# A change to a kernel

A Trainium2 kernel in raw Bass. Each change is traced through the code before it is run; then its result is given, and at the end why.

## The inputs

From the reference program:

~~~python
kernel_name = 'mk_vit_tower_d1_tok_img768_r4_dd4955'
~~~

The reference program's inputs, by name, type and shape:

~~~text
x: float32 [64, 3, 112, 112]
L0_tok_ln_gamma: float32 [3840]
L0_tok_ln_beta: float32 [3840]
L0_tok_W: float32 [3840, 192]
L0_tok_b: float32 [192]
L0_attn_w_attn: float32 [192, 576]
L0_attn_b_attn: float32 [576]
L0_attn_w_proj: float32 [192, 192]
L0_attn_b_proj: float32 [192]
L0_ffn_Ws: float32 [192, 8]
L0_ffn_bs: float32 [8]
L0_ffn_W1: float32 [8, 192, 768]
L0_ffn_b1: float32 [8, 768]
L0_ffn_W2: float32 [8, 768, 192]
L0_ffn_b2: float32 [8, 192]
~~~

## The kernel

This version passes the check below. Parts that the changes do not touch are left out, as marked.

~~~python
from collections import namedtuple
from contextlib import ExitStack
import concourse.bass as bass
from concourse import mybir
from concourse.alu_op_type import AluOpType as ALU
F32 = mybir.dt.float32
BF16 = mybir.dt.bfloat16
I32 = mybir.dt.int32
U32 = mybir.dt.uint32
ACT = mybir.ActivationFunctionType
AX = mybir.AxisListType.X
IMAGES, CH, SIDE, PATCH = 64, 3, 112, 16
GRID = SIDE // PATCH
SEQ = GRID * GRID
TOKENS = IMAGES * SEQ
DIM = 192
HALF = DIM // 2
HEADS, DH = 12, 16
HEAD_PAIRS = HEADS // 2
GROUPS = (slice(0, 4), slice(4, HEADS))
SMALL, LARGE = 4 * DH, 8 * DH
EXPERTS, FFN = 8, 768
SHIFTS = 5
PATCH_DIM = PATCH * PATCH * SHIFTS * CH
LN_EPS = 1e-5
# ... lines 26 to 32 stand in the diff
MULTIPLICITIES = (5, 4, 3, 1)
TILE = 128
TILES = (TOKENS + EXPERTS * (TILE - 1)) // TILE
FT = FFN // 128
FH = FT // 2
ROW = 2 * DIM
VALUES = 5
INDEX, PROB = slice(0, 2), slice(2, 5)
SKIP = 8192
Step = namedtuple("Step", "n half par quad ring")
def window():
# ... lines 44 to 51 left out
    for m in MULTIPLICITIES:
# ... lines 53 to 55 left out
        rows = -(-len(mine) // CHUNKS)
        multiplicity += [m] * rows
        base += rows
    return place, multiplicity
WINDOW, MULTIPLICITY = window()
KROWS = len(MULTIPLICITY)
_at = 0
def _columns(n):
    global _at
    _at += n
    return slice(_at - n, _at)
# ... lines 67 to 69 left out
C_HEADS = (_columns(4), _columns(8))
# ... lines 71 to 79 left out
C_WIDTH = _at
def at_least(eng, sem, value):
    if not isinstance(value, int) or value > 0:
        eng.wait_ge(sem, value)
def fixed_steps(i, count):
    def at(k):
        n = i + k
        return Step(n, n // 2, n % 2, n // 4, n % 4) if 0 <= n < count else None
    return at
def moving_steps(j, u):
    def at(k):
        c = 5 + u + k
        return Step(j * 4 + c, j * 2 + c // 2, c % 2, j + c // 4, c % 4)
    return at
def blocks_loop(eng, body):
    trips = (BLOCKS - 8) // 4
    for i in range(-3, 5):
        body(fixed_steps(i, BLOCKS))
# ... lines 98 to 100 left out
    for i in range(5 + 4 * trips, BLOCKS - 1):
        body(fixed_steps(i, BLOCKS))
def pairs_loop(eng, body, block_body, blocks_first=False):
    for i in range(-1, 5):
        steps = [(body, fixed_steps(i, PAIRS))]
        if 0 <= i < 4:
            steps.insert(0 if blocks_first else 1, (block_body, fixed_steps(BLOCKS - 1 + i, BLOCKS)))
        for step, at in steps:
            step(at)
# ... lines 110 to 122 left out
def build(nc, consts, xcol, wtok, gamma, beta, tok_b, wqkv, wproj, wrouter, w1, w2, b2, out):
    assert PAIRS % 4 == 0 and TILES % 4 == 0
    with ExitStack() as ctx:
        def sb(name, shape, dt=F32):
            return ctx.enter_context(nc.sbuf_tensor(name, shape, dt))
        def bank(name):
            return ctx.enter_context(nc.psum_tensor(name, [128, 512], F32))
# ... lines 130 to 134 left out
        cst = sb("cst", [128, C_WIDTH])
        ident = cst[:, C_IDENT]
# ... lines 137 to 143 left out
        wqkv_sb = sb("wqkv_sb", [HALF + 1, 2, 3 * DIM])
        wproj_sb = sb("wproj_sb", [HALF + 1, 2, DIM])
        wrouter_sb = sb("wrouter_sb", [HALF + 1, 2, EXPERTS])
# ... lines 147 to 153 left out
        sqr = [sb(f"sqr{i}", [KROWS, 128]) for i in range(2)]
        c0_half = sb("c0_half", [128, DIM])
        tok_st = sb("tok_st", [128, 2])
        tok_m2 = sb("tok_m2", [128, 1])
        tok_var = sb("tok_var", [128, 1])
        tok_rs = sb("tok_rs", [128, 1])
        hb = [sb(f"hb{i}", [128, DIM]) for i in range(2)]
        bn1, mv1, ve1, rs1 = (sb(n, [128, k]) for n, k in (("bn1", 6), ("mv1", 2), ("ve1", 1), ("rs1", 1)))
        bn2, mv2, ve2, rs2 = (sb(n, [128, k]) for n, k in (("bn2", 6), ("mv2", 2), ("ve2", 1), ("rs2", 1)))
        xn = [sb(f"xn{i}", [128, DIM]) for i in range(2)]
# ... lines 164 to 171 stand in the diff
        ss = sb("ss", [128, HEADS, SEQ])
# ... lines 173 to 189 stand in the diff
        r_den = sb("r_den", [128, PAIRS])
        r_prob = sb("r_prob", [128, PAIRS])
        r_eq = sb("r_eq", [128, PAIRS, EXPERTS])
        r_w = sb("r_w", [128, PAIRS, EXPERTS])
        r_wm = sb("r_wm", [128, PAIRS])
        r_ohb = sb("r_ohb", [128, PAIRS, EXPERTS], BF16)
        before_b = sb("before_b", [128, 128], BF16)
        valid_b = sb("valid_b", [128, 128], BF16)
        iota_b = sb("iota_b", [128, 128], BF16)
        one1 = sb("one1", [128, EXPERTS * PAIRS])
# ... lines 200 to 233 left out
        w1s = [x_mem[0:HALF + 1, 2 * i:2 * i + 2].rearrange("k a f -> k (a f)")[:, 0:2 * FFN]
               .rearrange("k (a f) -> k a f", a=2) for i in range(2)]
        g = [sb(f"g{i}", [128, ROW]) for i in range(4)]
        gT = sb("gT", [HALF + 1, 2, 128])
# ... lines 238 to 252 left out
        xp_done = sem("xp_done")
        sq_done, sqr_done, tok_mm = sem("sq_done"), sem("sqr_done"), sem("tok_mm")
        st_done, m2_done, var_done, tok_rstd, hb_done = (
            sem("st_done"), sem("m2_done"), sem("var_done"), sem("tok_rstd"), sem("hb_done"))
        bn1_done, mv1_done, ve1_done, rs1_done, xn_done = (
            sem("bn1_done"), sem("mv1_done"), sem("ve1_done"), sem("rs1_done"), sem("xn_done"))
        t1_mm, xnT_done, qk_mm, v_mm, qk_sb, km_done, v_sb = (
            sem("t1_mm"), sem("xnT_done"), sem("qk_mm"), sem("v_mm"), sem("qk_sb"), sem("km_done"), sem("v_sb"))
        s_mm, smax, ssub, p_done, pt_mm, pt_sb = (
            sem("s_mm"), sem("smax"), sem("ssub"), sem("p_done"), sem("pt_mm"), sem("pt_sb"))
        pv_mm, rden_done, o_done, t2_mm, oT_done, pj_mm = (
            sem("pv_mm"), sem("rden_done"), sem("o_done"), sem("t2_mm"), sem("oT_done"), sem("pj_mm"))
# ... lines 265 to 267 left out
        t3_mm, x2T_done, lg_mm, lg_done = sem("t3_mm"), sem("x2T_done"), sem("lg_mm"), sem("lg_done")
# ... lines 269 to 271 left out
        index_ready, index_placed = sem("index_ready"), sem("index_placed")
        prob_ready, prob_placed, prob_read = sem("prob_ready"), sem("prob_placed"), sem("prob_read")
        eid_done, idx_done = sem("eid_done"), sem("idx_done")
        w1_in = [sem(f"w1_in{i}") for i in range(2)]
        g_in = [sem(f"g_in{i}") for i in range(4)]
        gt_mm, gT_done, up_mm, gelu_done, down_mm = (
            sem("gt_mm"), sem("gT_done"), sem("up_mm"), sem("gelu_done"), sem("down_mm"))
        yb_done, res_done = sem("yb_done"), sem("res_done")
        g_at_done, s_at_done = sem("g_at_done"), sem("s_at_done")
        res_out = [sem(f"res_out{i}") for i in range(2)]
# ... lines 282 to 287 stand in the diff
            for n in range(0, PAIRS, 8):
                for v in range(values.start, values.stop):
                    ins = eng.tensor_tensor(tile_v[:, n:n + 8, v, :], tile_oh[:, n:n + 8, :],
                                            vals[:, n:n + 8, v].unsqueeze(2).to_broadcast([128, 8, TILES]), ALU.mult)
                ins.then_inc(ready, 1)
        block = ctx.enter_context(nc.Block())
        @block.sync
        def _(sp):
            for c in range(CHUNKS):
                sp.dma_start(wt_in[:, c], wtok[:, c]).then_inc(wt_in_sem[c], 16)
            def load_x(b):
                at_least(sp, tok_mm, b.n - 3)
                at_least(sp, sq_done, b.n - 3)
                src = xcol[bass.ds(b.n, 1)].rearrange("a k c t -> (a k) c t")
                sp.dma_start(xt[b.ring][:], src).then_inc(x_in[b.ring], 16)
            def store_embedding(b):
                sp.wait_ge(hb_done, b.n + 1)
                rows = LAST_ROWS if isinstance(b.n, int) and b.n == BLOCKS - 1 else 128
                sp.dma_start(h0_dram[bass.ds(b.n * 128, rows), :], hb[b.par][0:rows, :]).then_inc(hb_out[b.par], 16)
# ... lines 307 to 312 left out
            def load_second_layer(p):
                if isinstance(p.n, int) and p.n == 0:
                    sp.wait_ge(c0_half_mm, 1)
                    sp.wait_ge(centred, CHUNKS)
                    sp.dma_start(b2_sb[:], b2.unsqueeze(0).to_broadcast([128, EXPERTS, DIM])).then_inc(w2_in, 16)
                width = EXPERTS * FT * DIM // PAIRS
                part = bass.ds(p.n * width, width)
                sp.dma_start(w2_sb[:].rearrange("k e f d -> k (e f d)")[:, part],
                             w2.rearrange("k e f d -> k (e f d)")[:, part]).then_inc(w2_in, 16)
            def load_embedding(p):
                if isinstance(p.n, int) and p.n == 0:
                    for i in range(2):
                        sp.wait_ge(hb_out[i], 16 * ((BLOCKS + 1 - i) // 2))
                at_least(sp, h1_done, p.n - 3)
                for a in range(2):
                    sp.dma_start(h0[p.ring][a * SLOT:a * SLOT + SEQ, :],
                                 h0_dram[bass.ds(p.n * PAIR_TOKENS + a * SEQ, SEQ), :]).then_inc(h0_in[p.ring], 16)
            def store_rows(p):
                sp.wait_ge(xn2_done, p.n + 1)
                for a in range(2):
                    sp.dma_start(rows_dram[bass.ds(p.n * PAIR_TOKENS + a * SEQ, SEQ), :],
                                 row[p.par][a * SLOT:a * SLOT + SEQ, :]).then_inc(row_out[p.par], 16)
            def body(pair):
                if p := pair(-1):
                    load_embedding(p)
                if p := pair(0):
                    load_second_layer(p)
                if p := pair(-3):
# ... lines 341 to 343 left out
            def tile_body(tile):
                if t := tile(2):
                    at_least(sp, up_mm, 2 * (t.n - 1))
                    e = sp.value_load(eid[0:1, bass.ds(t.n, 1)], min_val=0, max_val=EXPERTS - 1)
                    sp.dma_start(w1s[t.par][:], w1[bass.ds(e, 1)].rearrange("e k c f -> (e k) c f"))\
# ... lines 349 to 354 left out
        def _(pe):
            def sum_beta(first):
                for s in range(SHIFTS):
                    for i in range(2):
                        c = first + i
                        if s == 0:
                            pe.wait_ge(wt_in_sem[c], 16)
                        mm = pe.matmul(c0_ps[i * 64:(i + 1) * 64, 0:DIM],
                                       bet[:, c, s:s + 1].to_broadcast([KROWS, 64]), wt_in[:, c, s, :],
                                       start=(first == 0 and s == 0), stop=(first == CHUNKS - 2 and s == SHIFTS - 1))
                return mm
# ... lines 366 to 368 left out
            for c in range(CHUNKS):
                if c % 2 == 0 and c + 2 < CHUNKS:
                    last = sum_beta(c + 2)
                    if c + 4 == CHUNKS:
                        last.then_inc(c0_half_mm, 1)
                pe.wait_ge(weff_step, 2 * (SHIFTS - 1) * (c // 2 + 1) - 1 + c % 2)
                mm = pe.matmul(c1_ps[:, 0:DIM], ones[0:KROWS, :], weff[:, c, 0:DIM],
                               start=(c == 0), stop=(c == CHUNKS - 1))
            mm.then_inc(c1_mm, 1)
            def fold_beta():
                pe.wait_ge(c0_half_sb, 1)
                pe.wait_ge(consts_in, 16)
                pe.matmul(c0_ps[:, 256:256 + DIM], cst[:, C_PICK].to_broadcast([128, 128]), c0_half[:, :],
                          start=True, stop=False)
                pe.matmul(c0_ps[:, 256:256 + DIM], ones[0:1, :], tokb[:, :], start=False, stop=True).then_inc(c0_mm, 1)
            def tokens(b):
                pe.wait_ge(x_in[b.ring], 16 * (b.quad + 1))
                at_least(pe, hb_done, b.n - 3)
                y = y_ps[b.ring]
                for c in range(CHUNKS):
                    if isinstance(b.n, int) and b.n == 0:
                        pe.wait_ge(centred, c + 1)
                    pe.matmul(y[:, 0:DIM + 1], xt[b.ring][:, c, :], weff[:, c, :],
                              start=(c == 0), stop=(c == CHUNKS - 1))
                pe.wait_ge(sqr_done, b.n + 1)
                pe.matmul(y[:, DIM + 1:DIM + 2], sqr[b.par][:, :], cst[0:KROWS, C_MEAN],
                          start=True, stop=True).then_inc(tok_mm, 1)
            def turn(src, dst, n, ready, done):
                pe.wait_ge(ready, n + 1)
                for k in range(2):
                    mm = pe.transpose(dst[0:HALF, k * 128:(k + 1) * 128],
                                      src[:, k * HALF:(k + 1) * HALF], ident)
                mm.then_inc(done, 1)
            def block_body(block):
                if b := block(0):
                    tokens(b)
                    if isinstance(b.n, int) and b.n == 0:
                        fold_beta()
                if b := block(-3):
                    at_least(pe, xnT_done, b.n)
                    if isinstance(b.n, int) and b.n == BLOCKS - 1:
                        pe.wait_ge(x2T_done, 1)
# ... lines 411 to 444 stand in the diff
                pe.wait_ge(km_done, p.n + 1)
                for gr in range(2):
                    at_least(pe, pt_sb, 2 * p.n - 1 + gr)
# ... lines 448 to 457 stand in the diff
            def turn_probs(p, gr):
                pe.wait_ge(p_done, 2 * p.n + 1 + gr)
                for i in range(heads_of(gr) // 2):
                    h = GROUPS[gr].start + 2 * i
                    mm = pe.transpose(s_ps[gr][:, i * 128:(i + 1) * 128],
                                      pr[:, h:h + 2, :].rearrange("p h t -> p (h t)"), ident)
# ... lines 464 to 476 stand in the diff
                at_least(pe, h1_done, p.n)
                for k in range(2):
                    kr = HALF + 1 - k
                    mm = pe.matmul(pj_ps, oT[0:kr, k, :], wproj_sb[0:kr, k, :],
                                   start=(k == 0), stop=(k == 1))
                mm.then_inc(pj_mm, 1)
            def router(p):
                pe.wait_ge(x2T_done, p.n + 1)
# ... lines 485 to 495 stand in the diff
                if p := pair(-1):
                    scores(p)
                if p := pair(-2):
                    if isinstance(p.n, int) and p.n == 0:
                        pe.wait_ge(hb_done, BLOCKS)
                    at_least(pe, oT_done, p.n)
                    turn(o, t2_ps, p.n, o_done, t2_mm)
                if p := pair(-3):
# ... lines 504 to 509 stand in the diff
                if p := pair(-1):
                    turn_probs(p, 0)
                if p := pair(-2):
                    project(p)
                if p := pair(-1):
                    turn_probs(p, 1)
                if p := pair(-3):
                    router(p)
                if p := pair(-1):
# ... lines 519 to 523 left out
            pe.matmul(s_ps[1][:, 0:PAIRS * EXPERTS], valid_b[:, :], flat, start=True, stop=True)\
                .then_inc(r_sb, 1)
            def place(values, dst, ready, done):
                for n in range(PAIRS):
                    if n % 8 == 0:
                        pe.wait_ge(slots_ready, n // 8 + 1)
                        pe.wait_ge(ready, n // 8 + 1)
                    mm = pe.matmul(dst[:, 0:TILES * (values.stop - values.start)], slot_oh[:, n, :],
                                   tile_v[:, n, values, :].rearrange("p v t -> p (v t)"),
                                   start=(n == 0), stop=(n == PAIRS - 1))
# ... lines 534 to 540 stand in the diff
                at_least(pe, gT_done, t.n)
                for k in range(2):
                    mm = pe.transpose(t3_ps[0:HALF, k * 128:(k + 1) * 128],
                                      g[t.ring][:, k * HALF:(k + 1) * HALF], ident)
                mm.then_inc(gt_mm, 1)
            def up(t):
                pe.wait_ge(gT_done, t.n + 1)
                if isinstance(t.n, int) and t.n == 1:
                    pe.wait_ge(prob_read, 1)
                pe.wait_ge(w1_in[t.par], 16 * (t.half + 1))
                for hb in range(2):
                    at_least(pe, gelu_done, 2 * (t.n - 2) + 1 + hb)
                    for i in range(FH):
                        f = hb * FH + i
                        for k in range(2):
                            kr = HALF + 1 - k
                            mm = pe.matmul(h_ps[t.par][hb][:, i * TILE:(i + 1) * TILE],
                                           w1s[t.par][0:kr, k, f * 128:(f + 1) * 128], gT[0:kr, k, :],
                                           start=(k == 0), stop=(k == 1))
                    mm.then_inc(up_mm, 1)
            def down(t):
                e = pe.value_load(eid[0:1, bass.ds(t.n, 1)], min_val=0, max_val=EXPERTS - 1)
                at_least(pe, yb_done, t.n - 1)
                for f in range(FT):
                    if f % FH == 0:
                        pe.wait_ge(gelu_done, 2 * t.n + 1 + f // FH)
                    mm = pe.matmul(out_ps[t.par][:, 0:DIM], hT[t.par][:, f, :],
                                   w2_sb[:, bass.ds(e, 1), f, :].rearrange("p e d -> p (e d)"),
                                   start=(f == 0), stop=(f == FT - 1))
                mm.then_inc(down_mm, 1)
            def tile_body(tile):
                if t := tile(0):
                    up(t)
                    if isinstance(t.n, int) and t.n == 0:
                        place(PROB, v_ps, prob_ready, prob_placed)
# ... lines 576 to 582 left out
        def _(act):
            act.dma_start(cst[:], consts).then_inc(consts_in, 16)
# ... lines 585 to 592 left out
            act.wait_ge(c0_half_mm, 1)
            act.copy(c0_half[:], c0_ps[:, 0:DIM]).then_inc(c0_half_sb, 1)
            act.dma_start(wqkv_sb[:], wqkv).then_inc(wq_in, 16)
            act.dma_start(wproj_sb[:], wproj).then_inc(wq_in, 16)
            act.dma_start(wrouter_sb[:], wrouter).then_inc(wq_in, 16)
            def square(b):
                act.wait_ge(x_in[b.ring], 16 * (b.quad + 1))
                at_least(act, sqr_done, b.n - 1)
                act.activation(sq[b.par][:], xt[b.ring][:], ACT.Square).then_inc(sq_done, 1)
            def copy_block(b):
# ... lines 603 to 613 stand in the diff
                act.copy(dst[0:HALF, :, :].rearrange("k a t -> k (a t)"), src[0:HALF, 0:256]).then_inc(done, 1)
            def exps(p, gr):
                act.wait_ge(ssub, 2 * p.n + 1 + gr)
                at_least(act, pt_mm, 2 * p.n - 1 + gr)
# ... lines 618 to 627 stand in the diff
                    act.wait_ge(pt_mm, 2 * p.n + 1 + gr)
                    first, pairs = GROUPS[gr].start // 2, heads_of(gr) // 2
                    act.copy(prT[:, first:first + pairs, :].rearrange("p h s -> p (h s)"),
                             s_ps[gr][:, 0:pairs * 128]).then_inc(pt_sb, 1)
            act.wait_ge(init_done, 1)
            def block_body(block):
                if b := block(2):
                    square(b)
                if b := block(-3):
# ... lines 637 to 643 stand in the diff
                if p := pair(-1):
                    exps(p, 0)
                if p := pair(-3):
                    copy_turned(x2T, t3_ps, t3_mm, lg_mm, p.n, x2T_done)
# ... lines 648 to 655 stand in the diff
            def gelus(t):
                h_ps = ((s0_ps, s1_ps), (qk_ps, v_ps))
                at_least(act, down_mm, t.n - 1)
                for hb in range(2):
                    act.wait_ge(up_mm, 2 * t.n + 1 + hb)
                    act.activation(hT[t.par][:, hb * FH:(hb + 1) * FH, :].rearrange("p f t -> p (f t)"),
                                   h_ps[t.par][hb][:, 0:FH * TILE], ACT.Gelu).then_inc(gelu_done, 1)
            def copy_rows(t):
                act.wait_ge(gt_mm, t.n + 1)
                at_least(act, up_mm, 2 * t.n)
                act.copy(gT[0:HALF, :, :].rearrange("k a t -> k (a t)"), t3_ps[0:HALF, 0:256]).then_inc(gT_done, 1)
            def tile_body(tile):
                if t := tile(0):
                    gelus(t)
                if t := tile(1):
                    copy_rows(t)
            tiles_loop(act, tile_body)
        @block.gpsimd
        def _(pool):
            for x in h0:
                x_zero = pool.memset(x[:], 0.0)
            x_zero.then_inc(h0_zero, 1)
# ... lines 678 to 692 stand in the diff
                pool.tensor_tensor(ve[:], mv[:, 1:2], cst[:, C_EPS], ALU.add).then_inc(ve_sem, 1)
                pool.wait_ge(ve_sem, n + 1)
                pool.tensor_tensor(rs[:], ve[:], cst[:, C_POWER], ALU.pow).then_inc(done, 1)
            def token_deviation(p):
                pool.wait_ge(st_done, p.n + 1)
                pool.tensor_tensor(tok_m2[:], tok_st[:, 0:1], tok_st[:, 0:1], ALU.mult).then_inc(m2_done, 1)
                pool.wait_ge(m2_done, p.n + 1)
                pool.tensor_tensor(tok_var[:], tok_st[:, 1:2], tok_m2[:], ALU.subtract).then_inc(var_done, 1)
                pool.wait_ge(var_done, p.n + 1)
                pool.tensor_tensor(tok_rs[:], tok_var[:], cst[:, C_POWER], ALU.pow).then_inc(tok_rstd, 1)
# ... lines 703 to 707 left out
            def body(pair):
                if p := pair(0):
                    mask_k(p)
                if p := pair(-2):
# ... lines 712 to 718 left out
            def gather(t):
                at_least(pool, res_done, t.n - 3)
                apart(pool)
                pool.tensor_copy(g_at[t.ring][:], gather_at[:, bass.ds(t.n, 1)]).then_inc(g_at_done, 1)
                pool.wait_ge(g_at_done, t.n + 1)
                apart(pool)
                pool.indirect_dma_start(g[t.ring][:, :], None, rows_dram[:, :],
                                        bass.IndirectOffsetOnAxis(ap=g_at[t.ring][:, 0:1], axis=0))\
                    .then_inc(g_in[t.ring], 16)
            def scatter(t):
                pool.wait_ge(res_done, t.n + 1)
                at_least(pool, res_out[t.par], t.half * 16)
                apart(pool)
                pool.tensor_copy(s_at[t.par][:], scatter_at[:, bass.ds(t.n, 1)]).then_inc(s_at_done, 1)
                pool.wait_ge(s_at_done, t.n + 1)
                apart(pool)
                pool.indirect_dma_start(out_rows, bass.IndirectOffsetOnAxis(ap=s_at[t.par][:, 0:1], axis=0),
# ... lines 736 to 745 left out
        def _(dve):
            dve.memset(ones[:], 1.0)
            dve.memset(one1[:], 1.0)
            for x in (*xp, oT, x2T, gT):
                dve.memset(x[HALF:HALF + 1, :, :], 1.0)
            dve.memset(pr[:, :, SEQ:SLOT], 0.0)
            dve.memset(r_prev[:, 0:1], 0.0)
            for v in vb:
                dve.memset(v[0:SLOT, :, :, DH + 1:2 * DH + 2], 0.0)
                dve.memset(v[SLOT:128, :, :, 0:DH + 1], 0.0)
                dve.memset(v[0:SLOT, :, :, DH:DH + 1], 1.0)
                last = dve.memset(v[SLOT:128, :, :, 2 * DH + 1:2 * DH + 2], 1.0)
            last.then_inc(init_done, 1)
            dve.wait_ge(gb_in, 16 * 3)
            step = 0
            for first in range(0, CHUNKS, 2):
                for s in range(1, SHIFTS):
                    for c in (first, first + 1):
# ... lines 764 to 767 left out
                        dve.scalar_tensor_tensor(out=weff[:, c, 0:DIM], in0=wt_in[:, c, s, :],
                                                 scalar=gam[:, c, s:s + 1], in1=weff[:, c, 0:DIM],
                                                 op0=ALU.mult, op1=ALU.add).then_inc(weff_step, 1)
                        step += 1
            dve.wait_ge(consts_in, 16)
            for c in range(CHUNKS):
                dve.tensor_copy(weff[:, c, DIM:DIM + 1], cst[0:KROWS, C_MEAN])
            dve.wait_ge(c1_mm, 1)
            dve.tensor_scalar(c1[:], c1_ps[:, 0:DIM], cst[:, C_MEAN], None, ALU.mult).then_inc(c1_sb, 1)
            dve.wait_ge(c1_sb, 1)
            for c in range(CHUNKS):
                dve.tensor_tensor(weff[:, c, 0:DIM], weff[:, c, 0:DIM], c1[0:KROWS, :], ALU.subtract)\
                    .then_inc(centred, 1)
            dve.tensor_copy(valid_b[:], cst[:, C_VALID].to_broadcast([128, 128]))
            dve.tensor_copy(before_b[:], cst[:, C_BEFORE])
# ... lines 783 to 802 stand in the diff
                dve.tensor_reduce(sqr[b.par][:, :], sq[b.par][:].rearrange("k c t -> k t c"), AX, ALU.add).then_inc(sqr_done, 1)
            def shift_scores(p):
                for gr in range(2):
                    heads = GROUPS[gr]
                    dve.wait_ge(s_mm, 2 * p.n + 1 + gr)
                    v = s_ps[gr][:, 0:heads_of(gr) * SEQ].rearrange("p (h t) -> p h t", t=SEQ)
                    dve.tensor_reduce(smx[:, heads], v, AX, ALU.max).then_inc(smax, 1)
                    dve.wait_ge(smax, 2 * p.n + 1 + gr)
                    at_least(dve, p_done, 2 * p.n - 1 + gr)
                    dve.tensor_tensor(ss[:, heads, :], v,
                                      smx[:, heads].unsqueeze(2).to_broadcast([128, heads_of(gr), SEQ]),
                                      ALU.subtract).then_inc(ssub, 1)
# ... lines 815 to 821 stand in the diff
                v = v_ps[:, 0:DIM].rearrange("p (a h d) -> p a h d", a=2, h=HEAD_PAIRS)
                dve.tensor_copy(vb[p.par][0:SLOT, :, :, 0:DH], v[0:SLOT])
                dve.tensor_copy(vb[p.par][SLOT:128, :, :, DH + 1:2 * DH + 1], v[SLOT:128])\
                    .then_inc(v_sb, 1)
            def statistics(p, src, bn, mv, src_done, bn_sem, mv_sem):
                dve.wait_ge(src_done, p.n + 1)
                dve.bn_stats(bn[:], src).then_inc(bn_sem, 1)
                dve.wait_ge(bn_sem, p.n + 1)
                apart(dve)
                dve.bn_aggr(mv[:], bn[:]).then_inc(mv_sem, 1)
            def add_residual(p):
                dve.wait_ge(pj_mm, p.n + 1)
                dve.wait_ge(h0_in[p.ring], 32 * (p.quad + 1))
                at_least(dve, row_out[p.par], p.half * 32)
                at_least(dve, t3_mm, p.n - 1)
                dve.tensor_tensor(row[p.par][:, DIM:ROW], pj_ps, h0[p.ring][:], ALU.add).then_inc(h1_done, 1)
                statistics(p, row[p.par][:, DIM:ROW], bn2, mv2, h1_done, bn2_done, mv2_done)
            def second_norm(p):
                dve.wait_ge(mv2_done, p.n + 1)
                dve.wait_ge(rs2_done, p.n + 1)
                dve.tensor_scalar(row[p.par][:, 0:DIM], row[p.par][:, DIM:ROW], mv2[:, 0:1], rs2[:, 0:1],
                                  ALU.subtract, ALU.mult).then_inc(xn2_done, 1)
            def token_statistics(b):
                dve.wait_ge(tok_mm, b.n + 1)
                y = y_ps[b.ring]
                dve.tensor_copy(tok_st[:, 0:1], y[:, DIM:DIM + 1])
                dve.tensor_scalar(tok_st[:, 1:2], y[:, DIM + 1:DIM + 2], LN_EPS, None, ALU.add).then_inc(st_done, 1)
            def embed(b):
                if isinstance(b.n, int) and b.n == 0:
                    dve.wait_ge(c0_mm, 1)
                    dve.tensor_copy(c0[:], c0_ps[:, 256:256 + DIM]).then_inc(c0_sb, 1)
                    dve.wait_ge(c0_sb, 1)
                dve.wait_ge(tok_rstd, b.n + 1)
                at_least(dve, hb_out[b.par], b.half * 16)
                dve.scalar_tensor_tensor(out=hb[b.par][:], in0=y_ps[b.ring][:, 0:DIM], scalar=tok_rs[:, 0:1], in1=c0[:],
                                         op0=ALU.mult, op1=ALU.add).then_inc(hb_done, 1)
                statistics(b, hb[b.par][:], bn1, mv1, hb_done, bn1_done, mv1_done)
            def first_norm(b):
                dve.wait_ge(mv1_done, b.n + 1)
                at_least(dve, t1_mm, b.n - 1)
                dve.wait_ge(rs1_done, b.n + 1)
                dve.tensor_scalar(xn[b.par][:], hb[b.par][:], mv1[:, 0:1], rs1[:, 0:1],
                                  ALU.subtract, ALU.mult).then_inc(xn_done, 1)
# ... lines 865 to 875 left out
            def body(pair):
                if p := pair(-2):
                    normalise_mix(p)
                if p := pair(-3):
                    second_norm(p)
                if p := pair(-1):
                    shift_scores(p)
                if p := pair(0):
                    copy_v(p)
                if p := pair(-2):
                    add_residual(p)
                if p := pair(-3):
# ... lines 888 to 890 left out
            def step_(ins):
                done[0] += 1
                ins.then_inc(r_step, 1)
                dve.wait_ge(r_step, done[0])
            def over_experts(x):
                return x.unsqueeze(2).to_broadcast([128, PAIRS, EXPERTS])
            dve.wait_ge(lg_done, PAIRS)
# ... lines 898 to 900 left out
            step_(dve.tensor_tensor(r_w[:], r_eq[:],
                                    cst[:, C_FIRST].unsqueeze(1).to_broadcast([128, PAIRS, EXPERTS]), ALU.mult))
# ... lines 903 to 905 left out
            dve.tensor_copy(vals[:, :, 0], cst[:, C_TOKEN].to_broadcast([128, PAIRS]))
            dve.tensor_copy(vals[:, :, 1], cst[:, C_PAIR])
# ... lines 908 to 911 left out
            step_(dve.tensor_tensor_scan(r_cum[:].rearrange("p e a -> p (e a)"), one1[:],
                                         r_tot[:].rearrange("p e a -> p (e a)"), 0.0, ALU.mult, ALU.add))
# ... lines 914 to 919 left out
            step_(dve.tensor_tensor_scan(r_end[:], one1[:, 0:EXPERTS], r_nt[:], 0.0, ALU.mult, ALU.add))
            step_(dve.tensor_tensor(r_ends[:], r_end[:].unsqueeze(1).to_broadcast([128, TILES, EXPERTS]),
                                    cst[:, C_IOTA][:, 0:TILES].unsqueeze(2).to_broadcast([128, TILES, EXPERTS]),
# ... lines 923 to 926 left out
            step_(dve.scalar_tensor_tensor(out=r_base[:], in0=r_start[:], scalar=float(TILE), in1=r_prev[:],
                                           op0=ALU.mult, op1=ALU.subtract))
            step_(dve.tensor_tensor(r_off2[:], r_cum[:], r_base[:].unsqueeze(2).to_broadcast([128, EXPERTS, PAIRS]),
                                    ALU.add))
            step_(dve.tensor_tensor(r_off3[:], before, r_off2[:].rearrange("p e a -> p a e"), ALU.add))
            step_(dve.tensor_tensor(r_pos4[:], r_off3[:], r_ohb[:], ALU.mult))
# ... lines 933 to 937 left out
            step_(dve.scalar_tensor_tensor(out=r_div[:], in0=r_divi[:], scalar=1.0,
                                           in1=cst[:, C_JUNK].to_broadcast([128, PAIRS]),
                                           op0=ALU.mult, op1=ALU.add))
            dve.tensor_tensor(tile_oh[:], r_div[:].unsqueeze(2).to_broadcast([128, PAIRS, TILES]),
                              iota_b[:, 0:TILES].unsqueeze(1).to_broadcast([128, PAIRS, TILES]), ALU.is_equal)\
                .then_inc(places_done, 1)
            for n in range(0, PAIRS, 8):
                dve.tensor_tensor(slot_oh[:, n:n + 8, :], r_mod[:, n:n + 8].unsqueeze(2).to_broadcast([128, 8, 128]),
                                  iota_b[:].unsqueeze(1).to_broadcast([128, 8, 128]), ALU.is_equal).then_inc(slots_ready, 1)
            dve.wait_ge(index_placed, 1)
            step_(dve.tensor_copy(got[:, INDEX], o_ps[:, 0:2 * TILES].rearrange("p (v t) -> p v t", v=2)))
            dve.tensor_scalar(g_empty[:], got[:, 0], 0.0, float(SKIP), ALU.is_equal, ALU.mult)
            step_(dve.scalar_tensor_tensor(out=g_idx[:], in0=got[:, 1], scalar=float(PAIR_TOKENS), in1=got[:, 0],
                                           op0=ALU.mult, op1=ALU.add))
# ... lines 952 to 956 left out
            step_(dve.reciprocal(r_prob[:], r_den[:]))
            step_(dve.tensor_copy(vals[:, :, 2], r_prob[:]))
            step_(dve.tensor_tensor(r_res[:], r_prob[:], vals[:, :, 2], ALU.subtract))
            step_(dve.tensor_copy(vals[:, :, 3], r_res[:]))
            step_(dve.tensor_tensor(r_res2[:], r_res[:], vals[:, :, 3], ALU.subtract))
            step_(dve.tensor_copy(vals[:, :, 4], r_res2[:]))
            tile_values(dve, PROB, prob_ready)
            dve.wait_ge(prob_placed, 1)
            dve.tensor_copy(got[:, PROB], v_ps[:, 0:3 * TILES].rearrange("p (v t) -> p v t", v=3)).then_inc(prob_read, 1)
# ... lines 966 to 972 stand in the diff
                    e = dve.value_load(eid[0:1, bass.ds(t.n, 1)], min_val=0, max_val=EXPERTS - 1)
                    dve.wait_ge(down_mm, t.n + 1)
                    at_least(dve, res_done, t.n)
                    dve.tensor_tensor(yb[:], out_ps[t.par][:, 0:DIM],
                                      b2_sb[:, bass.ds(e, 1), :].rearrange("p e d -> p (e d)"), ALU.add).then_inc(yb_done, 1)
                    dve.wait_ge(yb_done, t.n + 1)
                    at_least(dve, res_out[t.par], t.half * 16)
                    dve.scalar_tensor_tensor(out=res[t.par][:], in0=yb[:], scalar=prob[:, bass.ds(t.n, 1)],
                                             in1=g[t.ring][:, DIM:ROW], op0=ALU.mult, op1=ALU.add).then_inc(res_done, 1)
            tiles_loop(dve, tile_body)
def constants():
# ... lines 984 to 988 left out
    c[:, C_BEFORE] = np.where((p[:, None] >= p[None, :]) & (p % SLOT < SEQ)[:, None], -1, 0)
    c[:, C_HEADS[0]] = p[:, None] % SMALL // DH == np.arange(4)[None, :]
    c[:, C_HEADS[1]] = p[:, None] // DH == np.arange(8)[None, :]
# ... lines 992 to 994 left out
    c[:, C_VALID] = (p % SLOT < SEQ)[:, None]
    c[:, C_JUNK] = (p % SLOT >= SEQ)[:, None] * 64.0
    c[:, C_TOKEN] = (p // SLOT * SEQ + p % SLOT + 1)[:, None]
# ... lines 998 to 1001 left out
def lay_out(inputs):
# ... lines 1003 to 1008 left out
    tokens = np.zeros((KROWS, CHUNKS, BLOCKS * 128), f32)
# ... lines 1010 to 1012 left out
    xcol = tokens.reshape(KROWS, CHUNKS, BLOCKS, 128).transpose(2, 0, 1, 3)
# ... lines 1014 to 1025 left out
    def halves(weight, bias):
        m = np.zeros((HALF + 1, 2, weight.shape[1]), f32)
        m[:HALF] = weight.reshape(2, HALF, -1).transpose(1, 0, 2)
        m[HALF, 0] = bias
        return m
    def qkv_order(m):
        q, k, v = m[..., :DIM], m[..., DIM:2 * DIM], m[..., 2 * DIM:]
        v = v.reshape(v.shape[:-1] + (HEAD_PAIRS, 2, DH)).swapaxes(-3, -2).reshape(v.shape)
        return np.concatenate([q[..., SMALL:], k[..., SMALL:], q[..., :SMALL], k[..., :SMALL], v], axis=-1)
# ... lines 1035 to 1048 left out
def kernel(**inputs):
# ... lines 1050 to 1056 left out
    out = nc.dram_tensor("out", (IMAGES, SEQ, DIM), F32, kind="ExternalOutput").ap()
# ... lines 1058 to 1060 left out
~~~

## The check

Each version is built for the chip and then run in the instruction-level simulator with its race detector on. The run must end, and the outputs must be finite and agree with the reference within bounds. A version can fail by a data race, a semaphore race, a deadlock, NaN or inf, wrong values, a read of memory that it has not written, or a refusal by the build. The simulator fills memory that was never written with NaN and refuses most reads of bytes that still belong to an earlier tile. The race detector takes semaphore waits and drains, with what follows from them, as order. Queue order serves between TensorE's matmuls and transposes, except in the row-tile case below; on another engine it does not order a compute instruction's write after an earlier compute instruction's read, whatever the distance. It also counts as data races, when nothing orders them, two engines on one PSUM bank and 32-partition quadrant, reads included; two matmuls from different row tiles of one tiling mode into one bank and quadrant; and two Pool instructions in which different Q7 cores both read or both write the same 16 partitions, the cores being counted from each operand's start partition. A wait on an engine's compute instruction covers its earlier compute instructions. Most reads of SBUF or PSUM bytes last written under another tensor's name are refused, padding included.

## Change 1, to the kernel above

~~~diff
--- before.py
+++ after.py
@@ -26,7 +26,8 @@
 PAIRS = IMAGES // 2
 SLOT = 64
 PAIR_TOKENS = 2 * SEQ
-SPAN = SEQ + SLOT
+DUO_TOKENS = 2 * PAIR_TOKENS
+SPAN = 3 * SEQ + SLOT
 BLOCKS = -(-TOKENS // 128)
 LAST_ROWS = TOKENS - (BLOCKS - 1) * 128
 CHUNKS = 8
@@ -164,8 +165,8 @@
         xnT = sb("xnT", [HALF, 2, BLOCKS * 128])
         xp = [sb(f"xp{i}", [HALF + 1, 2, SPAN]) for i in range(2)]
         h0 = [sb(f"h0_{i}", [128, DIM]) for i in range(4)]
-        qk = [sb(f"qk{i}", [128, 2 * PAIR_TOKENS + 2 * SEQ]) for i in range(2)]
-        q_small, k_small = 2 * PAIR_TOKENS, 2 * PAIR_TOKENS + SEQ
+        qk_large = [sb(f"qk_large{i}", [128, 2 * DUO_TOKENS]) for i in range(2)]
+        qk_small = [sb(f"qk_small{i}", [128, 2 * PAIR_TOKENS]) for i in range(2)]
         km_small = sb("km_small", [128, 4, SEQ])
         km_large = sb("km_large", [128, 2, 8, SEQ])
         vb = [sb(f"vb{i}", [128, 2, HEAD_PAIRS, 2 * (DH + 1)]) for i in range(2)]
@@ -173,17 +174,18 @@
         smx = sb("smx", [128, HEADS])
         pr = sb("pr", [128, HEADS, SLOT])
         prT = sb("prT", [128, HEAD_PAIRS, 128])
-        rden = sb("rden", [128, HEADS])
+        rden = sb("rden", [128, HEAD_PAIRS, 2])
         o = sb("o", [128, DIM])
         oT = sb("oT", [HALF + 1, 2, 128])
         row = [sb(f"row{i}", [128, ROW]) for i in range(2)]
         x2T = sb("x2T", [HALF + 1, 2, 128])
         logits = sb("logits", [128, PAIRS, EXPERTS])
-        qk_ps, v_ps, s0_ps, s1_ps, o_ps, t2_ps, t3_ps, lg_ps = (
-            bank(n) for n in ("qk_ps", "v_ps", "s0_ps", "s1_ps", "o_ps", "t2_ps", "t3_ps", "lg_ps"))
+        qk_ps, qs_ps, v_ps, s0_ps, s1_ps, o_ps, t2_ps, t3_ps = (
+            bank(n) for n in ("qk_ps", "qs_ps", "v_ps", "s0_ps", "s1_ps", "o_ps", "t2_ps", "t3_ps"))
+        lg_ps = t3_ps[:, 256:256 + EXPERTS]
         s_ps = (s0_ps, s1_ps)
         pj_ps = t2_ps[:, 256:256 + DIM]
-        y_ps, t1_ps, c1_ps, c0_ps = (t2_ps, o_ps, v_ps, lg_ps), t3_ps, s0_ps, s1_ps
+        y_ps, t1_ps, c1_ps, c0_ps = (t2_ps, qs_ps, v_ps, o_ps), t3_ps, s0_ps, s1_ps
         r_mx = sb("r_mx", [128, PAIRS])
         r_sh = sb("r_sh", [128, PAIRS, EXPERTS])
         r_ex = sb("r_ex", [128, PAIRS, EXPERTS])
@@ -282,6 +284,8 @@
         waited = [sem("waited_dve"), sem("waited_pool")]
         def apart(eng):
             eng.sem_inc(waited[0 if eng is nc.vector else 1], 1)
+        def first(p, a):
+            return p.par * PAIR_TOKENS + a * SEQ
         def heads_of(gr):
             return GROUPS[gr].stop - GROUPS[gr].start
         def tile_values(eng, values, ready):
@@ -411,34 +415,37 @@
                     turn(xn[b.par], t1_ps, b.n, xn_done, t1_mm)
             blocks_loop(pe, block_body)
             def project_qk(p):
-                pe.wait_ge(xp_done, p.n + 1)
-                at_least(pe, qk_sb, p.n)
+                pe.wait_ge(xp_done, p.half + 1)
+                if isinstance(p.n, int) and p.n == 0:
+                    pe.wait_ge(hb_done, BLOCKS - 3)
+                at_least(pe, qk_sb, p.half)
+                x = xp[p.ring // 2]
                 for m in range(2):
                     for k in range(2):
                         kr = HALF + 1 - k
-                        pe.matmul(qk_ps[:, m * PAIR_TOKENS:(m + 1) * PAIR_TOKENS],
-                                  wqkv_sb[0:kr, k, m * LARGE:(m + 1) * LARGE], xp[p.par][0:kr, k, 0:PAIR_TOKENS],
+                        pe.matmul(qk_ps[:, m * DUO_TOKENS:(m + 1) * DUO_TOKENS],
+                                  wqkv_sb[0:kr, k, m * LARGE:(m + 1) * LARGE], x[0:kr, k, 0:DUO_TOKENS],
                                   start=(k == 0), stop=(k == 1))
                 for m in range(2):
                     for k in range(2):
                         kr = HALF + 1 - k
+                        w = 2 * LARGE + m * SMALL
                         for a in range(2):
-                            w = 2 * LARGE + m * SMALL
-                            mm = pe.matmul(qk_ps[a * SLOT:(a + 1) * SLOT, q_small + m * SEQ:q_small + (m + 1) * SEQ],
-                                           wqkv_sb[0:kr, k, w:w + SMALL], xp[p.par][0:kr, k, a * SEQ:(a + 1) * SEQ],
-                                           start=(k == 0), stop=(k == 1))
+                            tokens_a = x[0:kr, k, 0:DUO_TOKENS].rearrange("k (j a t) -> k a j t", j=2, a=2)[:, a]
+                            mm = pe.matmul(qs_ps[a * SLOT:(a + 1) * SLOT, m * PAIR_TOKENS:(m + 1) * PAIR_TOKENS],
+                                           wqkv_sb[0:kr, k, w:w + SMALL], tokens_a, start=(k == 0), stop=(k == 1))
                 mm.then_inc(qk_mm, 1)
             def project_v(p):
                 if isinstance(p.n, int) and p.n == 0:
                     pe.wait_ge(hb_done, BLOCKS - 2)
                 at_least(pe, v_sb, p.n)
-                for a in range(2):
-                    for k in range(2):
-                        kr = HALF + 1 - k
-                        for odd in range(2):
-                            w = 2 * DIM + odd * HALF
+                for odd in range(2):
+                    w = slice(2 * DIM + odd * HALF, 2 * DIM + (odd + 1) * HALF)
+                    for a in range(2):
+                        for k in range(2):
+                            kr = HALF + 1 - k
                             mm = pe.matmul(v_ps[odd * SLOT:(odd + 1) * SLOT, a * HALF:(a + 1) * HALF],
-                                           xp[p.par][0:kr, k, a * SEQ:a * SEQ + SLOT], wqkv_sb[0:kr, k, w:w + HALF],
+                                           xp[p.ring // 2][0:kr, k, first(p, a):first(p, a) + SLOT], wqkv_sb[0:kr, k, w],
                                            start=(k == 0), stop=(k == 1))
                 mm.then_inc(v_mm, 1)
             def scores(p):
@@ -448,10 +455,10 @@
                     for a in range(2):
                         rows = slice(a * SLOT, (a + 1) * SLOT)
                         if gr == 0:
-                            q = qk[p.par][rows, q_small:q_small + SLOT]
+                            q = qk_small[p.ring // 2][rows, p.par * SEQ:p.par * SEQ + SLOT]
                             k = km_small[rows].rearrange("k h t -> k (h t)")
                         else:
-                            q = qk[p.par][:, a * SEQ:a * SEQ + SLOT]
+                            q = qk_large[p.ring // 2][:, first(p, a):first(p, a) + SLOT]
                             k = km_large[:, a].rearrange("k h t -> k (h t)")
                         mm = pe.matmul(s_ps[gr][rows, 0:heads_of(gr) * SEQ], q, k, start=True, stop=True)
                     mm.then_inc(s_mm, 1)
@@ -464,13 +471,17 @@
                 mm.then_inc(pt_mm, 1)
             def mix(p):
                 pe.wait_ge(v_sb, p.n + 1)
+                if isinstance(p.n, int) and p.n == 0:
+                    pe.wait_ge(hb_done, BLOCKS - 1)
                 at_least(pe, o_done, p.n)
                 for hp in range(HEAD_PAIRS):
                     for gr in range(2):
                         if 2 * hp == GROUPS[gr].start:
                             pe.wait_ge(pt_sb, 2 * p.n + 1 + gr)
-                    mm = pe.matmul(o_ps[:, hp * 68:(hp + 1) * 68], prT[:, hp, :], vb[p.par][:, :, hp, :],
-                                   start=True, stop=True)
+                    for a in range(2):
+                        mm = pe.matmul(o_ps[a * SLOT:(a + 1) * SLOT, hp * 34:(hp + 1) * 34],
+                                       prT[:, hp, a * SLOT:(a + 1) * SLOT], vb[p.par][:, a, hp, :],
+                                       start=True, stop=True)
                 mm.then_inc(pv_mm, 1)
             def project(p):
                 pe.wait_ge(oT_done, p.n + 1)
@@ -485,11 +496,11 @@
                 at_least(pe, lg_done, p.n)
                 for k in range(2):
                     kr = HALF + 1 - k
-                    mm = pe.matmul(lg_ps[:, 0:EXPERTS], x2T[0:kr, k, :], wrouter_sb[0:kr, k, :],
+                    mm = pe.matmul(lg_ps, x2T[0:kr, k, :], wrouter_sb[0:kr, k, :],
                                    start=(k == 0), stop=(k == 1))
                 mm.then_inc(lg_mm, 1)
             def body(pair):
-                if p := pair(0):
+                if (p := pair(0)) and p.par == 0:
                     if isinstance(p.n, int) and p.n == 0:
                         pe.wait_ge(wq_in, 16 * 3)
                     project_qk(p)
@@ -504,6 +515,7 @@
                     if isinstance(p.n, int) and p.n < 2:
                         pe.wait_ge(xnT_done, BLOCKS - 1 + p.n)
                     at_least(pe, x2T_done, p.n)
+                    at_least(pe, lg_done, p.n)
                     turn(row[p.par], t3_ps, p.n, xn2_done, t3_mm)
                 if p := pair(0):
                     project_v(p)
@@ -534,7 +546,7 @@
                 mm.then_inc(done, 1)
             place(INDEX, o_ps, index_ready, index_placed)
             h_ps = ((s0_ps, s1_ps), (qk_ps, v_ps))
-            out_ps = (lg_ps, t2_ps)
+            out_ps = (qs_ps, t2_ps)
             pe.wait_ge(w2_in, 16 * (PAIRS + 1))
             def turn_rows(t):
                 pe.wait_ge(g_in[t.ring], 16 * (t.quad + 1))
@@ -603,11 +615,12 @@
                 act.wait_ge(t1_mm, b.n + 1)
                 act.copy(xnT[:, :, bass.ds(b.n * 128, 128)],
                          t1_ps[0:HALF, 0:256].rearrange("k (a t) -> k a t", a=2)).then_inc(xnT_done, 1)
-            def copy_pair(p):
+            def copy_duo(p):
                 act.wait_ge(xnT_done, min(BLOCKS, (p.n * PAIR_TOKENS + SPAN - 1) // 128 + 1)
                             if isinstance(p.n, int) else BLOCKS)
-                at_least(act, v_mm, p.n - 1)
-                act.copy(xp[p.par][0:HALF, :, :], xnT[:, :, bass.ds(p.n * PAIR_TOKENS, SPAN)]).then_inc(xp_done, 1)
+                at_least(act, v_mm, p.n - 2)
+                act.copy(xp[p.ring // 2][0:HALF, :, :],
+                         xnT[:, :, bass.ds(p.n * PAIR_TOKENS, SPAN)]).then_inc(xp_done, 1)
             def copy_turned(dst, src, ready, used, n, done):
                 act.wait_ge(ready, n + 1)
                 at_least(act, used, n)
@@ -618,10 +631,11 @@
                 act.activation(pr[:, GROUPS[gr], 0:SEQ], ss[:, GROUPS[gr], :], ACT.Exp,
                                scale=float(DH) ** -0.5).then_inc(p_done, 1)
             def copy_qk(p):
-                act.wait_ge(qk_mm, p.n + 1)
-                at_least(act, s_mm, 2 * p.n - 2)
-                at_least(act, km_done, p.n - 1)
-                act.copy(qk[p.par][:], qk_ps[:, 0:2 * PAIR_TOKENS + 2 * SEQ]).then_inc(qk_sb, 1)
+                act.wait_ge(qk_mm, p.half + 1)
+                at_least(act, s_mm, 2 * (p.n - 2))
+                at_least(act, km_done, p.n - 2)
+                act.copy(qk_small[p.ring // 2][:], qs_ps[:, 0:2 * PAIR_TOKENS])
+                act.copy(qk_large[p.ring // 2][:], qk_ps[:, 0:2 * DUO_TOKENS]).then_inc(qk_sb, 1)
             def copy_probs(p):
                 at_least(act, pv_mm, p.n)
                 for gr in range(2):
@@ -637,7 +651,7 @@
                     copy_block(b)
             blocks_loop(act, block_body)
             def body(pair):
-                if p := pair(0):
+                if (p := pair(0)) and p.par == 0:
                     copy_qk(p)
                 if p := pair(-2):
                     copy_turned(oT, t2_ps, t2_mm, pj_mm, p.n, oT_done)
@@ -648,8 +662,8 @@
                 if p := pair(-1):
                     exps(p, 1)
                     copy_probs(p)
-                if p := pair(1):
-                    copy_pair(p)
+                if (p := pair(1)) and p.par == 0:
+                    copy_duo(p)
             pairs_loop(act, body, block_body)
             act.wait_ge(r_exp, 1)
             act.activation(r_ex[:], r_sh[:], ACT.Exp).then_inc(r_exp, 1)
@@ -678,15 +692,17 @@
             pool.wait_ge(init_done, 1)
             pool.wait_ge(consts_in, 16)
             def mask_k(p):
-                pool.wait_ge(qk_sb, p.n + 1)
+                pool.wait_ge(qk_sb, p.half + 1)
                 at_least(pool, s_mm, 2 * p.n)
-                def mask(dst, gr, at):
-                    k = qk[p.par][:, at:at + SEQ].unsqueeze(1).to_broadcast([128, heads_of(gr), SEQ])
-                    return pool.tensor_tensor(dst, k, cst[:, C_HEADS[gr]].unsqueeze(2)
+                def mask(dst, gr, k):
+                    return pool.tensor_tensor(dst, k.unsqueeze(1).to_broadcast([128, heads_of(gr), SEQ]),
+                                              cst[:, C_HEADS[gr]].unsqueeze(2)
                                               .to_broadcast([128, heads_of(gr), SEQ]), ALU.mult)
-                mask(km_small[:], 0, k_small)
+                at = PAIR_TOKENS + p.par * SEQ
+                mask(km_small[:], 0, qk_small[p.ring // 2][:, at:at + SEQ])
                 for a in range(2):
-                    last = mask(km_large[:, a], 1, PAIR_TOKENS + a * SEQ)
+                    at = DUO_TOKENS + first(p, a)
+                    last = mask(km_large[:, a], 1, qk_large[p.ring // 2][:, at:at + SEQ])
                 last.then_inc(km_done, 1)
             def inverse_deviation(mv, ve, rs, n, ready, ve_sem, done):
                 pool.wait_ge(ready, n + 1)
@@ -783,20 +799,13 @@
             dve.tensor_copy(iota_b[:], cst[:, C_IOTA])
             def normalise_mix(p):
                 dve.wait_ge(pv_mm, p.n + 1)
-                v = o_ps[:, 0:HEAD_PAIRS * 68].rearrange("p (h a o d) -> p a h o d", h=HEAD_PAIRS, a=2, o=2)
-                for a in range(2):
-                    rows = slice(a * SLOT, (a + 1) * SLOT)
-                    ins = dve.reciprocal(rden[rows, :].rearrange("p (h o) -> p h o", o=2), v[rows, a, :, :, DH])
-                ins.then_inc(rden_done, 1)
+                v = o_ps[:, 0:HEADS * (DH + 1)].rearrange("p (h d) -> p h d", h=HEADS)
+                dve.reciprocal(rden[:].rearrange("p a b -> p (a b)"), v[:, :, DH]).then_inc(rden_done, 1)
                 dve.wait_ge(rden_done, p.n + 1)
                 at_least(dve, t2_mm, p.n)
-                for a in range(2):
-                    rows = slice(a * SLOT, (a + 1) * SLOT)
-                    ins = dve.tensor_tensor(o[rows, :].rearrange("p (h o d) -> p h o d", h=HEAD_PAIRS, o=2),
-                                            v[rows, a, :, :, 0:DH],
-                                            rden[rows, :].rearrange("p (h o) -> p h o", o=2).unsqueeze(3)
-                                            .to_broadcast([SLOT, HEAD_PAIRS, 2, DH]), ALU.mult)
-                ins.then_inc(o_done, 1)
+                dve.tensor_tensor(o[:].rearrange("p (h d) -> p h d", h=HEADS), v[:, :, 0:DH],
+                                  rden[:].rearrange("p a b -> p (a b)").unsqueeze(2).to_broadcast([128, HEADS, DH]),
+                                  ALU.mult).then_inc(o_done, 1)
             def sum_squares(b):
                 dve.wait_ge(sq_done, b.n + 1)
                 at_least(dve, tok_mm, b.n - 1)
@@ -815,7 +824,7 @@
             def copy_logits(p):
                 dve.wait_ge(lg_mm, p.n + 1)
                 dve.tensor_copy(logits[:, bass.ds(p.n, 1), :].rearrange("p a e -> p (a e)"),
-                                lg_ps[:, 0:EXPERTS]).then_inc(lg_done, 1)
+                                lg_ps).then_inc(lg_done, 1)
             def copy_v(p):
                 dve.wait_ge(v_mm, p.n + 1)
                 at_least(dve, pv_mm, p.n - 1)
@@ -966,7 +975,7 @@
             dve.wait_ge(prob_read, 1)
             step_(dve.tensor_tensor(g_p12[:], got[:, 2], got[:, 3], ALU.add))
             step_(dve.tensor_tensor(prob[:], g_p12[:], got[:, 4], ALU.add))
-            out_ps = (lg_ps, t2_ps)
+            out_ps = (qs_ps, t2_ps)
             dve.wait_ge(w2_in, 16 * (PAIRS + 1))
             def tile_body(tile):
                 if t := tile(-1):
~~~

### Trace

1. The hunks in order.
- Constants: `DUO_TOKENS` = 196; `SPAN` 113 → 211.
- `xp` widens; `qk` becomes `qk_large` [128,392] and `qk_small` [128,196].
- `rden` becomes [128,6,2]; bank `lg_ps` is replaced by `qs_ps`; `lg_ps` = `t3_ps[:, 256:264]`; `y_ps` = (t2, qs, v, o).
- `first(p, a)` added.
- `project_qk`: counts by `p.half`, writes `qk_ps` and `qs_ps`, new `hb_done` wait; `project_v` reordered.
- `scores` reads the new tensors.
- `mix`: per-image matmuls, 34 columns each, new `hb_done` wait.
- `router` writes `lg_ps`; `project_qk` runs on even pairs only.
- `lg_done` wait before the `t3_ps` turn.
- `out_ps` uses `qs_ps` (PE and DVE).
- ACT: `copy_duo`, `copy_qk` with two copies, both on even pairs.
- Pool `mask_k` offsets; DVE `normalise_mix`, `copy_logits`.

2. Shapes. PAIRS = 32, BLOCKS = 25, `xnT` has 3200 columns. Last duo n=30: 2940+211 = 3151, inside; block 24 is copied whole. `project_v` reaches `first(1,1)`+64 = 147+64 = 211 = SPAN. `qk_ps` takes 392 ≤ 512 columns, `qs_ps` 196, `o_ps` 204. `scores` reads `qk_small` up to 49+64 = 113 and `qk_large` up to 211, all written by `copy_qk`. Growth is about 4 KiB per partition; the total cannot be formed from the printed lines. In `moving_steps`, `par` and `ring` are Python integers, so `p.par == 0` and `p.ring // 2` are static.

3. Does the name `first` survive to its uses? Inside the PE function `sum_beta(first)` has its own parameter. The ACT function assigns `first` inside `copy_probs`, the DVE function as its own loop variable; both are local, and neither calls the helper. PE and Pool see the helper.

4. Layouts. `tokens_a` is [k, j, t] for image a, so `qs_ps[a rows, m*98 + j*49 + t]`. q for pair parity par sits at `par*49`, k at `98 + par*49`: matches `scores` and `mask_k`. `qk_large` q at `first`, k at `196 + first`: matches. `mix`: head pair hp at columns hp*34, (o, d) inside, so head h = 2hp+o at h*17, which the rearrange with `h=HEADS` reads; `v[:, :, DH]` is the ones column. All 128 partitions of 0:204 are written. Junk rows (49..63 of each slot) take finite scores, and the denominators are sums of exponentials with a maximum term of 1.

5. Accumulation flags. In `project_qk` small part: k=0 a=0 (partitions 0–63, start), a=1 (64–127, start), then k=1 for each. The Trainium skill, "PSUM — Partial Sum Buffer", states that a first matmul clears the bits over the bank only for the quadrants it writes, so the two groups are independent. m=0 finishes before m=1 starts. `project_v` groups are now sequential. `router`'s start clears bits in the `t3_ps` bank, where only transposes live, and both its matmuls are adjacent.

6. `xp` ring. `copy_duo(n)` for n=4 overwrites `xp[0]`, read by `project_v` of pairs 0 and 1: `v_mm` ≥ 2 covers both, and the earlier `project_qk(0)`. `xp_done` counts duos; `project_qk(n)` waits half+1. `project_v(n+1)` follows on the PE queue behind that wait. `copy_duo(n)` is last in ACT's `body` of iteration n−1 and needs `project_v(n−3)`, long issued. For moving steps it waits `xnT_done` ≥ 25, which ACT produces itself in iterations 0..3. Fixed n=4: (392+210)//128+1 = 5, met.

7. `qk_large`/`qk_small` ring. `copy_qk(4)` waits `s_mm` ≥ 4 (scores of pairs 0, 1) and `km_done` ≥ 2. The increment on the second copy covers the first. `project_qk(n)` waits `qk_sb` ≥ half, the previous duo's copies out of both banks. `mask_k(n+1)` waits `qk_sb` ≥ half+1; `scores` follows `km_done`. No cycle appears.

8. `qs_ps` as `y_ps[1]`. Blocks with ring 1 end at 21; `embed(21)` increments `hb_done` to 22 = BLOCKS−3. This closes it, provided every `tokens` precedes the pair loop: `blocks_loop` runs i up to 23, so `tokens(24)` falls in `pairs_loop` i=0, on `y_ps[0]` = `t2_ps`, as before. `o_ps` is ring 3, last block 23, `hb_done` ≥ 24 = BLOCKS−1 in `mix(0)`. `v_ps` ring 2, block 22, count 23, unchanged. When DVE issues `embed(21)` and `embed(23)` is in left-out lines 865 to 875; the passing waits for 23 in `project_v(0)` and 25 at pair(−2) suggest the same reach. `project_qk(0)` waits 22 at the start of iteration 0, earlier than `project_v(0)`; `first_norm(21)` had to finish before PE's turn of block 21 at i=0 or before, and block 20's turn at i=23 precedes. `embed(21)` needs `tokens(21)`, Pool's deviation and `hb_out[1]` ≥ 160, all available.

9. The shared `t3_ps` bank, pair against pair. In PE iteration i: turn of pair p=i−3, later `router(p)`. ACT's `copy_turned(x2T, p)` reads after `t3_mm` ≥ p+1 and `lg_mm` ≥ p; `router(p)` waits `x2T_done` ≥ p+1; `copy_logits(p)` waits `lg_mm` ≥ p+1; the turn of p+1 waits `lg_done` ≥ p+1; ACT's next copy follows that turn. The chain is closed.

10. The same bank is also `t1_ps`. Remaining block turns: `block(-3)` at steps 24+i gives blocks 21, 22, 23, 24 at i = 0..3. Pair 0's turn and `router(0)` occur at i=3 too. PE's `pairs_loop` call is left out. The printed waits fix the order: block 24's turn waits `x2T_done` ≥ 1, pair 0's turn waits `xnT_done` ≥ 24, pair 1's waits ≥ 25. So block 24's turn comes after pair 0's turn, hence after body(3), which contains `router(0)`.

11. Follow it. `router(0)` writes `t3_ps[:, 256:264]` and increments `lg_mm` to 1. DVE `copy_logits(0)` then reads that bank on 128 partitions. PE later runs the transposes of block 24 into `t1_ps[0:96, 0:256]`, and that turn itself waits only on `xnT_done` ≥ 24, `x2T_done` ≥ 1 and `xn_done` ≥ 25. Does `xn_done` ≥ 25 cover `copy_logits(0)`? Only if DVE issues `first_norm(24)` after it. DVE's order stands in left-out lines. `copy_logits` is the pair(−3) step at i=3; `first_norm(24)` at offset −2 or less negative falls at i ≤ 2; at −3 it falls at i=3, after the body unless `blocks_first` is set.

12. Even in that favourable order `xn_done` would cover the read, and ACT's `copy_block(24)` follows `t1_mm` ≥ 25, so the case would close. In every other order nothing printed orders the DVE read against the PE write or against ACT's read of `t1_ps`: the new `lg_done` wait guards only the pair turn, and is skipped for p=0. Before the change `lg_ps` was a bank of its own and needed no such wait.

13. Expert phase. `out_ps[0]` = `qs_ps`: last read by `copy_qk(30)`, covered through `km_done` on PE. `turn_rows` on `t3_ps` follows the gather, which follows the routing after `lg_done` ≥ 32.

14. Weighing. Layouts, rings and flags close. The one open place is the `t3_ps` bank at i=3: the block-24 turn has no `lg_done` wait, and the printed lines leave it unordered against `copy_logits(0)`, same bank and quadrants 0–2. A pipeline with the turn at offset −3 most likely has its norm earlier. The forecast is a PSUM bank conflict reported as a data race.

Verdict before the run: it fails with a data race (chance of passing: 30 in 100).

### Result

The version failed with a data race.

~~~text
PsumBankConflict: PSUM bank conflict (core 0): PE WRITE(t3_ps) and the earlier DVE READ(t3_ps) both use PSUM bank 7, partitions 0-31, and nothing orders them: the earlier instruction is DVE instruction #277 and engine PE is only synchronized with DVE instructions through #271.
Prior Instruction I-4463 : DVE TensorCopy wait:S[lg_mm]>=1 out=[dt.float32@logits_set:[[256, 128], [1, 8]]] in=[dt.float32@t3_ps_set+256:[[512, 128], [1, 8]]]  update:S[lg_done]++1
Current Instruction I-1123 :  PE Matmult wait:S[xn_done]>=25 out=[dt.float32@t3_ps_set:[[512, 96], [1, 128]]] in=[dt.float32@cst_set:[[443, 128], [1, 128]], dt.float32@xn0_set:[[192, 128], [1, 96]]] start_tensor_calc=True stop_tensor_calc=True is_transpose=True tile_size=(128, 128) tile_position=(0, 0) 
~~~

## Trying a fix

Step 12 found this: PE's `t1_ps` transpose, waiting `xn_done` >= 25, knows DVE only through #271, while `copy_logits(0)` is #277. Block 24's turn needs `lg_done` >= 1. Waiting there suffices: `router(0)` already precedes it, and later pair turns already wait on `lg_done`.

~~~diff
--- before.py
+++ after.py
@@ -413,4 +413,5 @@
                     if isinstance(b.n, int) and b.n == BLOCKS - 1:
                         pe.wait_ge(x2T_done, 1)
+                        pe.wait_ge(lg_done, 1)
                     turn(xn[b.par], t1_ps, b.n, xn_done, t1_mm)
             blocks_loop(pe, block_body)
~~~

The new wait puts `copy_logits(0)` before block 24's transposes, and through `t1_mm` before ACT's `copy_block(24)`. A deadlock is unlikely: `router(0)` is issued earlier on PE, and DVE has already passed the norm of block 24 at #271. What remains is a fault hidden in later iterations or in the expert phase, but the rings and banks close in the printed lines. Chance of passing: 88 in 100.

The patched version passed the check.

The run confirms, in the simulator, that `lg_done` ≥ 1 orders block 24's transpose after `copy_logits(0)`; the patched version was not run on a chip. It cures the fault with real order and keeps the whole change. The `x2T_done` wait above it is redundant, as it was before the patch, since `router(0)`, earlier on PE, already waits for it. The try was wrong to put the norm of block 24 at #271. DVE's `body` has twelve instructions before its last `pair(-3)` step, where `copy_logits(0)` (#277) must stand in left-out lines, and no norm of a block is among them, so that norm comes before this body. Counted back without waits and semaphore increments, #271 is the last subtraction of `shift_scores(2)`, which PE knows through `p_done` in `turn_probs(2, 1)`. That DVE had passed the norm by #271 still holds.

## Why change 1 failed

The rule that decides the case is the check's: two engines on one PSUM bank and quadrant need an order, even at disjoint columns. The Trainium skill, "PSUM — Partial Sum Buffer", agrees. Before the change `lg_ps` was a separate bank, shared with `y_ps[3]` and `out_ps[0]` but not with `t1_ps`, which protected these lines. By that page an overlap on a chip would raise `PSUM_COLLISION` and could give wrong logits for pair 0 (not run).

The trace in hindsight. Steps 10 to 12 decided it. Step 10 did without PE's left-out `pairs_loop` call by using the printed waits. Step 11 had to leave DVE's order open, since those lines are left out, and step 14's "most likely has its norm earlier" was a guess; the message settles that the wait on the norm does not reach the copy. Step 8 also leaned on left-out lines; the patched version keeps those `hb_done` waits and passes, which settles them for the simulator only. Step 12's second exposure, ACT's read of `t1_ps` against the DVE copy, is ordered in the patched version through the new wait and `t1_mm`.

To carry over. When a PSUM tensor is moved into spare columns of another bank, list every alias of that bank (here `t1_ps`, `t3_ps`, `lg_ps`) and check that accesses by different engines to one quadrant of it, reads included, are ordered by waits or drains, including in the iterations where one loop's tail is interleaved with the next loop's start.
